# A change to a kernel

A Trainium2 kernel in raw Bass. Each change is traced through the code before it is run; then its result is given, and at the end why.

## The inputs

From the reference program:

~~~python
kernel_name = 'mk_adj_preln_d4_adj_r2_356be4'
~~~

The reference program's inputs, by name, type and shape:

~~~text
x: float32 [2048, 512]
adj: float32 [2048, 2048]
L0_gnn_W_seq: float32 [512, 512]
L0_gnn_a1: float32 [32]
L0_gnn_a2: float32 [32]
L0_gnn_W_out: float32 [512, 512]
L0_gnn_b_out: float32 [512]
L1_gnn_W: float32 [8, 512, 64]
L1_gnn_a1: float32 [8, 64]
L1_gnn_a2: float32 [8, 64]
L1_gnn_W1: float32 [256, 512]
L1_gnn_b1: float32 [256]
L1_gnn_W2: float32 [128, 256]
L1_gnn_b2: float32 [128]
L1_gnn_W3: float32 [256, 128]
L1_gnn_b3: float32 [256]
L1_gnn_W4: float32 [512, 256]
L1_gnn_b4: float32 [512]
L2_gnn_adj_scaling_factor: float32 []
L2_gnn_weight: float32 [512, 512]
L2_gnn_wgt_alpha: float32 []
L2_gnn_act_alpha: float32 []
L2_gnn_act_alpha2: float32 []
~~~

## The kernel

This version passes the check below. Parts that the changes do not touch are left out, as marked.

~~~python
from contextlib import ExitStack, contextmanager
import numpy as np
import concourse.bass as bass
from concourse import mybir
ALU = mybir.AluOpType
ACT = mybir.ActivationFunctionType
AXX = mybir.AxisListType.X
dt = mybir.dt
F32, F16, BF16, U8, I8, I32, FP8 = dt.float32, dt.float16, dt.bfloat16, dt.uint8, dt.int8, dt.int32, dt.float8e4
ds = bass.ds
P = 128
N, D = 2048, 512
NT = N // P
KT = D // P
CH = 4
NC = NT // CH
CW = CH * P
BANK = 512
MAGIC = 1.5 * 2.0 ** 23
EDGE = 64.0
VSCALE = 16.0
LO = 2048.0
EPS = 1e-5
SLOPE = 0.2
@contextmanager
def every(eng, start, end, step):
    with eng.Fori(start // step, end // step) as r:
        yield step * r
def passed(eng, sem):
    eng.sem_inc(sem, 1)
class Ring:
    def __init__(self, sem, depth):
        self.sem, self.depth = sem, depth
    def fill(self, eng):
        eng.sem_inc(self.sem, self.depth)
    def free(self, eng, t):
        eng.wait_ge(self.sem, t + 1)
    def over(self, eng, t):
        eng.wait_ge(self.sem, t + 1 + self.depth)
class Chain:
    def __init__(self, eng, sem, start=0):
        self.eng, self.sem, self.count = eng, sem, start
    def __call__(self, ins):
        ins.then_inc(self.sem, 1)
        self.count = self.count + 1
        self.eng.wait_ge(self.sem, self.count)
SEMS = []
def release(nc):
    nc.clear_and_free_semaphores(list(SEMS))
    SEMS.clear()
    nc.all_engine_barrier()
def scope(nc, ctx):
    def sb(name, shape, dtype):
        return ctx.enter_context(nc.sbuf_tensor(name, shape, dtype))
    def pb(name, shape, dtype=F32):
        return ctx.enter_context(nc.psum_tensor(name, shape, dtype))
    def sem(name):
        SEMS.append(nc.alloc_semaphore(name))
        return SEMS[-1]
    return sb, pb, sem
def prepare(nc, k):
    with ExitStack() as ctx:
        sb, pb, sem = scope(nc, ctx)
# ... lines 64 to 81 left out
        def _(sp):
            sp.dma_start(wt[:], k.w2.rearrange("(k p) n -> p k n", p=P)).then_inc(w_in, 16)
            for i, ap in enumerate((k.s_adj, k.s_wgt, k.s_act, k.s_act2)):
                sp.dma_start(k.scal[:, i:i + 1], ap.unsqueeze(0).to_broadcast([P, 1])).then_inc(sc_in, 16)
            for s in range(4):
                sp.dma_start(stage[s][:], k.adj[s * P:(s + 1) * P, :]).then_inc(adj_in[s], 16)
# ... lines 88 to 90 left out
            for i in range(2):
                for j in range(2):
                    sp.dma_start(av[:, 2 * i + j, :], k.a[i][j].unsqueeze(0).to_broadcast([P, D])).then_inc(wl_in, 16)
            with sp.Fori(1, NC) as c:
                for s in range(CH):
# ... lines 96 to 121 left out
            def tile(c, s, first):
                act.wait_ge(adj_in[s], 16 * c + 16)
                if not (first and s < 2):
                    act.wait_ge(a8_out[s % 2], 32 * c + 16 * (s // 2))
                act.activation(a8[s % 2][:], stage[s][:], ACT.Copy, scale=EDGE,
                               accum_out=k.rowcnt[:, ds(4 * c + s, 1)]).then_inc(made, 1)
# ... lines 128 to 154 left out
        def _(dve):
# ... lines 156 to 161 left out
            did(dve.tensor_scalar(st[:, 1:2], adj_ps[:, 7, 0:1], 1.0 / (D * D), None, ALU.mult))
            did(dve.tensor_scalar(wflat, wflat, st[:, 1:2], None, ALU.subtract))
            dve.wait_ge(wtot, 2)
            did(dve.tensor_scalar(st[:, 3:4], adj_ps[:, 7, 1:2], 1.0 / (D * D - 1), None, ALU.mult))
            dve.wait_ge(asteps, 2)
            did(dve.reciprocal(st[:, 5:6], st[:, 4:5]))
            dve.wait_ge(sc_in, 64)
            did(dve.reciprocal(st[:, 6:7], k.scal[:, 1:2]))
            did(dve.tensor_scalar(wflat, wflat, st[:, 5:6], st[:, 6:7], ALU.mult, ALU.mult))
            did(dve.tensor_scalar(wflat, wflat, 1.0, -1.0, ALU.min, ALU.max))
# ... lines 172 to 175 left out
            for i in range(2):
                H = k.heads[i]
                for j in range(2):
                    did(dve.tensor_tensor(prod[:], wl[i][:], av[:, 2 * i + j, :].unsqueeze(1).to_broadcast([P, KT, D]),
                                          ALU.mult))
                    for f in range(KT):
# ... lines 182 to 186 left out
            with dve.Fori(0, NC) as c:
                for s in range(CH):
                    dve.wait_ge(turned, 4 * c + (s + 1))
                    dve.tensor_scalar(k.AT8[:, :, ds(512 * c + 128 * s, P)],
                                      adj_ps[:, (s % 2) * 4:(s % 2) * 4 + 4, :].rearrange("p b (j r) -> p (b j) r", r=P),
                                      EDGE, None, ALU.mult).then_inc(taken.sem, 1)
            for q in range(NC):
                dve.wait_ge(cnt, q + 1)
                dve.tensor_scalar(k.empty[:, q * CW:(q + 1) * CW], adj_ps[:, q, :], 0.0, EDGE, ALU.is_equal,
                                  ALU.mult).then_inc(emp, 1)
            dve.wait_ge(emp, NC)
# ... lines 198 to 202 left out
def flip_empty(dve, k):
    a = k.AT8[:].bitcast(I32)
    e = k.empty[:].bitcast(I32).unsqueeze(1).to_broadcast([P, NT, N // 4])
    return dve.tensor_tensor(a, a, e, ALU.bitwise_xor)
def ln_stats_all(dve, k, s_stat):
    for t in range(NT):
        dve.bn_stats(k.bn6[:, t, :], k.X[:, t, :]).then_inc(s_stat, 1)
    for t in range(NT):
        dve.wait_ge(s_stat, t + 1)
        dve.bn_aggr(k.mv[:, t, :], k.bn6[:, t, :])
def ln_finish(k, act, dve, s_var, s_sd, did=None):
    if act is not None:
        act.wait_ge(s_var, 1)
        act.activation(k.sd[:], k.rv[:], ACT.Sqrt).then_inc(s_sd, 1)
        return
    dve.tensor_scalar(k.rv[:], k.mv[:, :, 1], EPS, None, ALU.add).then_inc(s_var, 1)
    dve.wait_ge(s_sd, 1)
    did(dve.reciprocal(k.rstd[:], k.sd[:]))
    newton(dve, did, k.rstd[:], k.rv[:], k.sd[:])
    did(dve.scalar_tensor_tensor(k.nmr[:], k.mv[:, :, 0], -1.0, k.rstd[:], ALU.mult, ALU.mult))
def newton(dve, did, r, v, tmp):
    did(dve.tensor_tensor(tmp, r, r, ALU.mult))
    did(dve.tensor_tensor(tmp, tmp, v, ALU.mult))
    did(dve.tensor_scalar(tmp, tmp, -0.5, 1.5, ALU.mult, ALU.add))
    did(dve.tensor_tensor(r, r, tmp, ALU.mult))
LN_STEPS = 6
def project(nc, k, i):
    H = k.heads[i]
    with ExitStack() as ctx:
        sb, pb, sem = scope(nc, ctx)
# ... lines 233 to 247 left out
        def _(sp):
            sp.dma_start(w[:], k.w[i].rearrange("(k p) n -> p k n", p=P)).then_inc(w_in, 16)
        @block.scalar
        def _(act):
# ... lines 252 to 254 left out
            def norm(c, s, first):
                t = 4 * c + s
                if not (first and s < 2):
                    act.wait_ge(t_done, t - 1)
                act.activation(h[s % 2][:], k.X[:, ds(t, 1), :].rearrange("p t n -> p (t n)"), ACT.Relu,
                               bias=k.nmr[:, ds(t, 1)], scale=k.rstd[:, ds(t, 1)]).then_inc(h_ready, 1)
            def values(c, s):
                t = 4 * c + s
                act.wait_ge(v_ready, t + 1)
                act.activation(k.V[:, ds(t, 1), :].rearrange("p t n -> p (t n)"), psV[s % 2][:], ACT.Copy).then_inc(v_taken.sem, 1)
            def chunk(c, first):
                for s in range(CH):
                    norm(c, s, first)
                    if s:
                        values(c, s - 1)
                values(c, CH - 1)
# ... lines 271 to 274 left out
        def _(dve):
# ... lines 276 to 278 left out
            def chunk(c, b):
                for s in range(CH):
                    t = 4 * c + s
                    dve.wait_ge(t_done, t + 1)
                    if s == 0 and not (isinstance(c, int) and c < 2):
                        dve.wait_ge(r_ready, c - 1)
                    dve.tensor_copy(hT[b][:, :, s * P:(s + 1) * P], psT[s % 2][:]).then_inc(hT_taken.sem, 1)
# ... lines 286 to 309 left out
            def turn(c, s):
                t = 4 * c + s
                pe.wait_ge(h_ready, t + 1)
                hT_taken.free(pe, t)
                for f in range(KT):
                    last = pe.transpose(psT[s % 2][:, f, :], h[s % 2][:, f * P:(f + 1) * P], k.ident[:])
                last.then_inc(t_done, 1)
            def values(c, s, b):
                t = 4 * c + s
                hT_taken.over(pe, t)
                v_taken.free(pe, t)
                for f in range(KT):
                    last = pe.matmul(psV[s % 2][:], hT[b][:, f, s * P:(s + 1) * P], w[:, f, :], start=(f == 0), stop=(f == KT - 1))
                last.then_inc(v_ready, 1)
# ... lines 324 to 341 left out
def factors(nc, k, i):
    H = k.heads[i]
    with ExitStack() as ctx:
        sb, pb, sem = scope(nc, ctx)
# ... lines 346 to 356 left out
        def _(sp):
            sp.dma_start(k.a_dram[0:H, :], k.arow[0:H, :]).then_inc(s_o, 16)
            sp.wait_ge(s_o, 16)
        @block.gpsimd
        def _(pool):
            pool.memset(f4[:], 0.0).then_inc(s_z, 1)
            pool.memset(f2[:], 0.0).then_inc(s_z, 1)
        @block.vector
        def _(dve):
# ... lines 366 to 375 left out
            dve.wait_ge(s_t, 1)
            dve.tensor_copy(k.bc[:, :, :, 0:H], ps2[:].rearrange("p t (q r) -> p q t r", q=2)[:, :, :, 0:H])
            for q in range(2):
                dve.wait_ge(s_t, 2)
                dve.tensor_copy(k.rc[:, q, :, 0:H], ps4[:, :, 32 * q:32 * q + H])
                dve.tensor_scalar(k.cc[:, q, :, 0:H], ps4[:, :, 64 + 32 * q:64 + 32 * q + H], VSCALE, None, ALU.mult)
        @block.scalar
        def _(act):
            act.wait_ge(s_z, 1)
            act.wait_ge(s_d, 3)
            act.activation(f4[64:64 + H, :], k.brow[0:H, :], ACT.Exp, bias=mx[:, 1:2]).then_inc(s_e, 1)
            act.activation(f4[96:96 + H, :], k.brow[0:H, :], ACT.Exp, bias=mx[:, 2:3], scale=SLOPE).then_inc(s_e, 1)
            act.wait_ge(s_d, 6)
            act.activation(f4[0:H, :], t1[:], ACT.Exp).then_inc(s_e, 1)
            act.activation(f4[32:32 + H, :], t2[:], ACT.Exp).then_inc(s_e, 1)
        @block.tensor
        def _(pe):
            pe.wait_ge(s_b, 2)
            for t in range(NT):
                last = pe.transpose(ps2[:, t, :], f2[:, t * P:(t + 1) * P], k.ident[0:64, 0:64])
            last.then_inc(s_t, 1)
            pe.wait_ge(s_e, 4)
            for t in range(NT):
                last = pe.transpose(ps4[:, t, :], f4[:, t * P:(t + 1) * P], k.ident[:])
            last.then_inc(s_t, 1)
def attend(nc, k, i):
    H = k.heads[i]
    DH = D // H
    W = DH + 1
    U = 2
    HW = N // U
    IT = HW // P
    G = 4
    GT = NT // G
    on_dve = k.on_dve[i]
    LAST = U * H
    with ExitStack() as ctx:
        sb, pb, sem = scope(nc, ctx)
        neg = [sb(f"neg{i}_{u}", [P, NT, HW], U8) for u in range(U)]
        pos = [sb(f"pos{i}_{u}", [P, NT, HW], U8) for u in range(U)]
        abc = [sb(f"abc{i}_{u}", [P, HW], F32) for u in range(U)]
        pair = [sb(f"pair{i}_{b}", [P, NT, 2, 2, W], F16) for b in range(2)]
        vf = sb(f"vf{i}", [P, NT, 2, W], F32)
        raw = [sb(f"raw{i}_{u}", [P, IT, 2, 2, W], F32) for u in range(U)]
        tot = sb(f"tot{i}", [P, IT, W], F32)
        inv = sb(f"inv{i}", [P, IT, 1], F32)
        ps = pb(f"att_ps{i}", [P, IT, BANK])
        a_in = [sem(f"a_in{i}_{u}") for u in range(U)]
        act_cmp, dve_cmp, cut, masks = (sem(f"{n}{i}") for n in ("act_cmp", "dve_cmp", "cut", "masks"))
        act_passed, pe_passed = sem(f"act_passed{i}"), sem(f"pe_passed{i}")
        rows_done = sem(f"rows_done{i}")
        out_ps = Ring(sem(f"out_ps{i}"), G)
        merged, summed, inverted, stored = (sem(f"{n}{i}") for n in ("merged", "summed", "inverted", "stored"))
        scaled, v_scaled, v_hi, v_rest, v_lo = (sem(f"{n}{i}") for n in ("scaled", "v_scaled", "v_hi", "v_rest", "v_lo"))
        block = ctx.enter_context(nc.Block())
        def started(n, lag=0):
            return not isinstance(n, int) or n >= lag
        def running(n, lag=0):
            return not isinstance(n, int) or lag <= n < LAST + lag
        @block.sync
        def _(sp):
            def load(n, j, head):
                u = j % U
                if started(n, U):
                    sp.wait_ge(masks, G * (n - 1))
                sp.dma_start(abc[u][:], k.a_dram[ds(head, 1), u * HW:(u + 1) * HW].to_broadcast([P, HW])).then_inc(a_in[u], 16)
            for n in range(4):
                load(n, n, n // 2)
            with every(sp, 2, H, 2) as h0:
                for j in range(4):
                    load(2 * h0 + j, j, h0 + j // 2)
        @block.scalar
        def _(act):
            def hi(h, b):
                act.wait_ge(v_scaled, h + 1)
                if started(h, 2):
                    act.wait_ge(rows_done, G * (2 * h - 2))
                act.activation(pair[b][:, :, :, 0, :], vf[:], ACT.Copy).then_inc(v_hi, 1)
            def step(n, j, h, head):
                u = j % U
                for g in range(G):
                    if running(n):
                        if g == 0:
                            act.wait_ge(a_in[u], 16 * head + 16)
                            if started(n, U):
                                act.wait_ge(rows_done, G * (n - 1))
                                passed(act, act_passed)
                        for jt in range(g * GT + on_dve[g], (g + 1) * GT):
                            last = act.activation(neg[u][:, jt, :].bitcast(I8), abc[u][:], ACT.Sign,
                                                  bias=k.bc[:, 0, jt, ds(head, 1)])
                        last.then_inc(act_cmp, 1)
                    if running(n, 1):
                        act.wait_ge(rows_done, G * (n - 1) + g + 1)
                        if g == 0 and started(n, 3):
                            act.wait_ge(summed, n - 2)
                        act.activation(raw[1 - u][:, 2 * g:2 * g + 2].rearrange("p t s l w -> p t (s l w)"),
                                       ps[:, 2 * g:2 * g + 2, 0:4 * W], ACT.Copy).then_inc(out_ps.sem, 1)
                    if g == 1 and u == 0 and running(n) and h:
                        hi(head + 1, 1 - j // 2)
            out_ps.fill(act)
            hi(0, 0)
            run(act, step, H)
        @block.vector
        def _(dve):
            def lo(h, b):
                dve.wait_ge(v_rest, h + 1)
                dve.tensor_scalar(pair[b][:, :, :, 1, :], vf[:], LO, None, ALU.mult).then_inc(v_lo, 1)
            def step(n, j, h, head):
                u = j % U
                nb, pbuf = neg[u][:].bitcast(I32), pos[u][:].bitcast(I32)
                at = k.AT8[:].bitcast(I32)[:, :, u * HW // 4:(u + 1) * HW // 4]
                def complement(g):
                    sl = slice(g * GT, (g + 1) * GT)
                    dve.wait_ge(cut, G * n + g + 1)
                    dve.tensor_tensor(pbuf[:, sl], nb[:, sl], at[:, sl], ALU.bitwise_xor).then_inc(masks, 1)
                if running(n, 2):
                    out_ps.over(dve, G * (n - 2) + G - 1)
                    r = raw[u][:].rearrange("p t s l w -> p (t s) l w")
                    dve.scalar_tensor_tensor(r[:, :, 0, :], r[:, :, 1, :], 1.0 / LO, r[:, :, 0, :], ALU.mult,
                                             ALU.add).then_inc(merged, 1)
                for g in range(G):
                    if running(n):
                        if g == 0:
                            dve.wait_ge(a_in[u], 16 * head + 16)
                            if started(n, U):
                                dve.wait_ge(rows_done, G * (n - 1))
                        for jt in range(g * GT, g * GT + on_dve[g]):
                            last = dve.tensor_scalar(neg[u][:, jt, :], abc[u][:], k.bc[:, 1, jt, ds(head, 1)], EDGE,
                                                     ALU.is_lt, ALU.mult)
                        last.then_inc(dve_cmp, 1)
                        if g:
                            complement(g - 1)
                        dve.wait_ge(dve_cmp, G * n + g + 1)
                        dve.wait_ge(act_cmp, G * n + g + 1)
                        sl = slice(g * GT, (g + 1) * GT)
                        dve.tensor_tensor(nb[:, sl], nb[:, sl], at[:, sl], ALU.bitwise_and).then_inc(cut, 1)
                    if g == 2 and running(n, 2):
                        dve.wait_ge(summed, n - 1)
                        if started(n, 3):
                            dve.wait_ge(stored, n - 2)
                        dve.reciprocal(inv[:], tot[:, :, DH:W]).then_inc(inverted, 1)
                if running(n):
                    complement(G - 1)
                    if u == 0 and h:
                        lo(head + 1, 1 - j // 2)
            lo(0, 0)
            run(dve, step, H)
        @block.gpsimd
        def _(pool):
            def scale(h):
                if started(h, 1):
                    pool.wait_ge(v_lo, h)
                for s in range(2):
                    col = k.cc[:, s, :, ds(h, 1)]
                    pool.tensor_tensor(vf[:, :, s, 0:DH], k.V[:, :, ds(h * DH, DH)], col.to_broadcast([P, NT, DH]), ALU.mult)
                    last = pool.tensor_copy(vf[:, :, s, DH:W], col)
                last.then_inc(v_scaled, 1)
            def rest(h, b):
                pool.wait_ge(v_hi, h + 1)
                pool.tensor_tensor(vf[:], vf[:], pair[b][:, :, :, 0, :], ALU.subtract).then_inc(v_rest, 1)
            def step(n, j, h, head):
                u = j % U
                if u == 0 and running(n) and h:
                    scale(head + 1)
                if running(n, 2):
                    prev = head - 1
                    r = raw[u]
                    pool.wait_ge(merged, n - 1)
                    for s in range(2):
                        last = pool.tensor_tensor(r[:, :, s, 0, :], r[:, :, s, 0, :],
                                                  k.rc[:, s, u * IT:(u + 1) * IT, ds(prev, 1)].to_broadcast([P, IT, W]), ALU.mult)
                    last.then_inc(scaled, 1)
                    pool.wait_ge(scaled, n - 1)
                    pool.tensor_tensor(tot[:], r[:, :, 0, 0, :], r[:, :, 1, 0, :], ALU.add).then_inc(summed, 1)
                if u == 0 and running(n) and h:
                    rest(head + 1, 1 - j // 2)
                if running(n, 2):
                    pool.wait_ge(inverted, n - 1)
                    pool.tensor_tensor(k.V[:, u * IT:(u + 1) * IT, ds(prev * DH, DH)], tot[:, :, 0:DH],
                                       inv[:].to_broadcast([P, IT, DH]), ALU.mult).then_inc(stored, 1)
            scale(0)
            rest(0, 0)
            run(pool, step, H)
        @block.tensor
        def _(pe):
            with every(pe, 0, H, 2) as h0:
                for j in range(4):
                    u, b, h = j % U, j // U, h0 + j // U
                    n = 2 * h0 + j
                    pe.wait_ge(v_hi, h + 1)
                    pe.wait_ge(v_lo, h + 1)
                    pe.wait_ge(masks, G * n + G)
                    for t in range(IT):
                        if t % 2 == 0:
                            out_ps.free(pe, G * n + t // 2)
                            passed(pe, pe_passed)
                        for c in range(NT):
                            for s, m in enumerate((pos[u], neg[u])):
                                last = pe.matmul(ps[:, t, 2 * W * s:2 * W * (s + 1)], m[:, c, t * P:(t + 1) * P].bitcast(FP8),
                                                 pair[b][:, c, s].rearrange("p l w -> p (l w)"),
                                                 start=(c == 0 and s == 0), stop=(c == NT - 1), skip_group_check=True)
                        if t % 2:
                            last.then_inc(rows_done, 1)
def run(eng, step, H):
    for n in range(4):
        step(n, n, True, n // 2)
    with every(eng, 2, H - 2, 2) as h0:
        for j in range(4):
            step(2 * h0 + j, j, True, h0 + j // 2)
    for n in range(2 * H - 4, 2 * H + 2):
        step(n, n % 4, n // 2 + 1 < H, n // 2)
def finish0(nc, k):
    with ExitStack() as ctx:
        sb, pb, sem = scope(nc, ctx)
        w = sb("wout", [P, KT, D], F32)
        bias = sb("bout", [P, D], F32)
        o = [sb(f"o0_{s}", [P, D], F32) for s in range(2)]
        oT = [sb(f"o0T_{s}", [P, KT, P], F32) for s in range(2)]
        z = [sb(f"z0_{s}", [P, D], F32) for s in range(2)]
        e = [sb(f"e0_{s}", [P, D], F32) for s in range(2)]
        psT = [pb(f"o_psT{s}", [P, KT, P]) for s in range(2)]
        psO = [pb(f"o_psO{s}", [P, D]) for s in range(2)]
        w_in, x_in, x_out = sem("o_w_in"), sem("o_x_in"), sem("o_x_out")
        o_copied, t_done, p_done, z_made, m_made, x_made, st_made = (
            sem(f"o_{n}") for n in ("copied", "turned", "product", "z", "m", "x", "stats"))
        r_made = sem("o_r")
        oT_taken, e_taken = Ring(sem("o_T_taken"), 2), Ring(sem("o_e_taken"), 2)
        block = ctx.enter_context(nc.Block())
        @block.sync
        def _(sp):
            sp.dma_start(w[:], k.w_out.rearrange("(k p) n -> p k n", p=P)).then_inc(w_in, 16)
            sp.dma_start(bias[:], k.b_out.unsqueeze(0).to_broadcast([P, D])).then_inc(w_in, 16)
            sp.dma_start(k.X[:], k.x.rearrange("(t p) n -> p t n", p=P)).then_inc(x_in, 16)
            with sp.Fori(0, NC) as c:
                sp.wait_ge(x_made, 4 * c + 4)
                sp.dma_start(k.x1_dram[ds(CW * c, CW), :].rearrange("(t p) n -> p t n", p=P),
                             k.X[:, ds(4 * c, 4), :]).then_inc(x_out, 16)
            sp.wait_ge(x_out, 16 * NC)
        @block.gpsimd
        def _(pool):
            def tile(c, s, first):
                t = 4 * c + s
                if not (first and s < 2):
                    pool.wait_ge(t_done, t - 1)
                pool.tensor_copy(o[s % 2][:], k.V[:, ds(t, 1), :].rearrange("p t n -> p (t n)")).then_inc(o_copied, 1)
            for s in range(CH):
                tile(0, s, True)
            with pool.Fori(1, NC) as c:
                for s in range(CH):
                    tile(c, s, False)
        @block.tensor
        def _(pe):
            pe.wait_ge(w_in, 32)
            def turn(c, s):
                t = 4 * c + s
                pe.wait_ge(o_copied, t + 1)
                oT_taken.free(pe, t)
                for f in range(KT):
                    last = pe.transpose(psT[s % 2][:, f, :], o[s % 2][:, f * P:(f + 1) * P], k.ident[:])
                last.then_inc(t_done, 1)
            def product(c, s):
                t = 4 * c + s
                oT_taken.over(pe, t)
                z_free(pe, c, s)
                for f in range(KT):
                    last = pe.matmul(psO[s % 2][:], oT[s % 2][:, f, :], w[:, f, :], start=(f == 0), stop=(f == KT - 1))
                last.then_inc(p_done, 1)
            def z_free(pe, c, s):
                if not (isinstance(c, int) and s < 2):
                    pe.wait_ge(z_made, 4 * c + (s - 1))
            def chunk(c):
                turn(c, 0)
                for s in range(CH):
                    if s + 1 < CH:
                        turn(c, s + 1)
                    product(c, s)
# ... lines 652 to 655 left out
        def _(act):
            oT_taken.fill(act)
            e_taken.fill(act)
            def expo(c, s):
                t = 4 * c + s
                act.wait_ge(m_made, t + 1)
                act.activation(e[s % 2][:], e[s % 2][:], ACT.Exp).then_inc(e_taken.sem, 1)
            def chunk(c, first):
                for s in range(CH):
                    t = 4 * c + s
                    act.wait_ge(t_done, t + 1)
                    if not (first and s < 2):
                        act.wait_ge(p_done, t - 1)
                    act.activation(oT[s % 2][:], psT[s % 2][:], ACT.Copy).then_inc(oT_taken.sem, 1)
                    if s:
                        expo(c, s - 1)
                expo(c, CH - 1)
# ... lines 673 to 698 left out
def aggregate(dve, k, st_made):
    dve.wait_ge(st_made, NT)
    for t in range(NT):
        dve.bn_aggr(k.mv[:, t, :], k.bn6[:, t, :])
def finish1(nc, k):
    with ExitStack() as ctx:
        sb, pb, sem = scope(nc, ctx)
# ... lines 706 to 727 left out
        RELUS = 5
        STEPS = 4
        @block.sync
        def _(sp):
            for dst, src in ((w1[:], k.m_w1.rearrange("(k p) n -> p k n", p=P)), (w2[:], k.m_w2.rearrange("(k p) n -> p k n", p=P)),
                             (w3[:], k.m_w3), (w4[:], k.m_w4.rearrange("(k p) n -> p k n", p=P)), (b1[:], k.m_b1),
                             (b2[:], k.m_b2), (b3[:], k.m_b3), (b4[:], k.m_b4.unsqueeze(0).to_broadcast([P, D]))):
                sp.dma_start(dst, src).then_inc(w_in, 16)
            sp.dma_start(k.X[:], k.x1_dram[:].rearrange("(t p) n -> p t n", p=P)).then_inc(x_in, 16)
        @block.vector
        def _(dve):
            dve.wait_ge(w_in, 128)
            dve.wait_ge(x_in, 16)
            def enc(c, s, first):
# ... lines 742 to 749 left out
                dve.wait_ge(e_made, t + 1)
                if not (first and s < 2):
                    dve.wait_ge(t_done, t - 1)
                dve.scalar_tensor_tensor(en[s % 2][:], q, -1.0, a, ALU.add, ALU.add).then_inc(en_made, 1)
                dve.wait_ge(t_done, t + 1)
                if s == 0 and not first:
                    dve.wait_ge(relu, RELUS * c - 3)
                dve.tensor_copy(eT[:, :, s * P:(s + 1) * P], psT[s % 2][:]).then_inc(eT_made, 1)
            def out(c, s):
                t = 4 * c + s
                x = k.X[:, ds(t, 1), :].rearrange("p t n -> p (t n)")
                dve.wait_ge(p_done, t + 1)
                dve.tensor_tensor(z[:], psO[s][:], b4[:], ALU.add).then_inc(z_made, 1)
                dve.wait_ge(z_made, t + 1)
                dve.tensor_tensor(x, x, z[:], ALU.add).then_inc(x_made, 1)
                dve.wait_ge(x_made, t + 1)
                dve.bn_stats(k.bn6[:, ds(t, 1), :].rearrange("p t n -> p (t n)"), x).then_inc(st_made, 1)
# ... lines 767 to 778 left out
            def expo(c, s):
                act.wait_ge(steps, STEPS * (4 * c + s) + 3)
                act.activation(e[s % 2][:], e[s % 2][:], ACT.Exp).then_inc(e_made, 1)
            def relus(c):
                for r, (dst, bias) in enumerate(((o1[:, 0, :], b1[:, 0:1]), (o1[:, 1, :], b1[:, 1:2]), (o2[:], b2[:]),
                                                 (o3[:, 0, :], b3[:, 0:1]), (o3[:, 1, :], b3[:, 1:2]))):
                    act.wait_ge(layer, RELUS * c + r + 1)
                    act.activation(dst, psM[(r + 1) % 2][:] if r > 1 else psM[r][:], ACT.Relu, bias=bias).then_inc(relu, 1)
# ... lines 787 to 795 left out
        def _(pe):
            pe.wait_ge(w_in, 128)
            def turns(c):
                for s in range(CH):
                    t = 4 * c + s
                    pe.wait_ge(en_made, t + 1)
                    if s >= 2 or not isinstance(c, int):
                        pe.wait_ge(eT_made, t - 1)
                    for f in range(KT):
                        last = pe.transpose(psT[s % 2][:, f, :], en[s % 2][:, f * P:(f + 1) * P], k.ident[:])
                    last.then_inc(t_done, 1)
            def mlp(c):
                pe.wait_ge(eT_made, 4 * c + 4)
                for r in range(2):
                    if not (isinstance(c, int) and c == 0):
                        pe.wait_ge(relu, RELUS * c)
                    for f in range(4):
# ... lines 813 to 822 left out
                for s in range(CH):
                    t = 4 * c + s
                    if not (isinstance(c, int) and c == 0):
                        pe.wait_ge(z_made, t - 3)
                    for f in range(2):
# ... lines 828 to 834 left out
def support(nc, k):
    with ExitStack() as ctx:
        sb, pb, sem = scope(nc, ctx)
# ... lines 838 to 849 left out
        def _(dve):
# ... lines 851 to 857 left out
            def quant(c, s, first):
                t = 4 * c + s
                a = h[s % 2][:]
                did = Chain(dve, h_steps, 2 * t)
                dve.wait_ge(h_ready, t + 1)
                did(dve.tensor_scalar(a, a, sc[:, 10:11], 1.0, ALU.mult, ALU.min))
                did(dve.tensor_scalar(a, a, 15.0, MAGIC, ALU.mult, ALU.add))
                if not (first and s < 2):
                    dve.wait_ge(t_done, t - 1)
                dve.tensor_scalar(xq[s % 2][:], a, -MAGIC, None, ALU.add).then_inc(x_ready, 1)
            def supp(c, s):
                t = 4 * c + s
                a = y[s % 2][:]
                did = Chain(dve, y_steps, 2 * t)
                dve.wait_ge(s_done, t + 1)
                dve.tensor_scalar(a, psS[s % 2][:], sc[:, 4:5], sc[:, 5:6], ALU.mult, ALU.mult).then_inc(y_first, 1)
                dve.wait_ge(y_first, t + 1)
                did(dve.tensor_scalar(a, a, 0.0, sc[:, 11:12], ALU.max, ALU.mult))
                did(dve.tensor_scalar(a, a, 1.0, 15.0, ALU.min, ALU.mult))
                dve.tensor_scalar(k.Q[:, ds(t, 1), :].rearrange("p t n -> p (t n)"), a, MAGIC, -MAGIC, ALU.add, ALU.add)
            def chunk(c, first):
                quant(c, 0, first)
                for s in range(CH):
                    if s + 1 < CH:
                        quant(c, s + 1, first)
                    supp(c, s)
# ... lines 884 to 888 left out
        def _(act):
            ln_finish(k, act, None, s_var, s_sd)
            act.wait_ge(s_ln, LN_STEPS)
            def norm(c, s, first):
                t = 4 * c + s
                if not (first and s < 2):
                    act.wait_ge(x_ready, t - 1)
                act.activation(h[s % 2][:], k.X[:, ds(t, 1), :].rearrange("p t n -> p (t n)"), ACT.Relu,
                               bias=k.nmr[:, ds(t, 1)], scale=k.rstd[:, ds(t, 1)]).then_inc(h_ready, 1)
            def take(c, s, first):
                t = 4 * c + s
                act.wait_ge(t_done, t + 1)
                if not (first and s < 2):
                    act.wait_ge(s_done, t - 1)
                act.activation(qT[s % 2][:], psT[s % 2][:, :, 0:P], ACT.Copy).then_inc(qT_made, 1)
            def chunk(c, first):
                norm(c, 0, first)
                for s in range(CH):
                    if s + 1 < CH:
                        norm(c, s + 1, first)
                    take(c, s, first)
            chunk(0, True)
            with act.Fori(1, NC) as c:
                chunk(c, False)
        @block.tensor
        def _(pe):
            def tile(c, s, first):
                t = 4 * c + s
                pe.wait_ge(x_ready, t + 1)
                if not (first and s < 2):
                    pe.wait_ge(qT_made, t - 1)
                for f in range(KT):
                    last = pe.transpose(psT[s % 2][:, f, 0:P], xq[s % 2][:, f * P:(f + 1) * P], k.identb[:])
                last.then_inc(t_done, 1)
                pe.wait_ge(qT_made, t + 1)
                if not (first and s < 2):
                    pe.wait_ge(y_first, t - 1)
                for f in range(KT):
# ... lines 927 to 933 left out
ZS = 1024.0
YS = 32.0
def propagate(nc, k):
    with ExitStack() as ctx:
        sb, pb, sem = scope(nc, ctx)
        S8 = sb("S8", [P, NT, N], U8)
        I4 = sb("I4", [P, P], FP8)
        Z = k.V[:].bitcast(F16).rearrange("p t (m n) -> p t m n", m=2)
        junkb = sb("junkb", [P, N], BF16)
        Y = sb("Y", [P, NT, 2, D], F16)
# ... lines 944 to 949 left out
        bn = sb("l_bn", [P, 2, 6], F32)
        ps = pb("l_ps", [P, 8, BANK])
        a_in = [sem(f"l_a_in{q}") for q in range(4)]
        names = ("sum_dve", "diag", "deg", "deg_steps", "col", "prod", "x", "ln", "sd", "h", "z", "zhi", "zlo", "i4", "taken")
        summed, diag, deg_made, deg_steps, c_made, p_done, x_made, ln, sd_made, h_made, z_made, z_hi, z_lo, i4, taken = (
            sem(f"l_{n}") for n in names)
        s_out, root, s_scal, pe_passed, dve_passed = (sem(f"l_{n}") for n in ("out", "root", "scal", "pe_passed", "dve_passed"))
        block = ctx.enter_context(nc.Block())
        LNS = 9
        @block.sync
        def _(sp):
            for q in range(4):
                sp.dma_start(S8[:, 4 * q:4 * q + 4, :], k.a8_dram[q * CW:(q + 1) * CW, :].rearrange("(t p) n -> p t n", p=P)).then_inc(a_in[q], 16)
            with sp.Fori(0, NT) as t:
                sp.wait_ge(taken, 2 * NT + t + 1)
                sp.dma_start(k.out[ds(P * t, P), :], k.X[:, ds(t, 1), :].rearrange("p t n -> p (t n)")).then_inc(s_out, 16)
            sp.wait_ge(s_out, 16 * NT)
        def flat(x, t):
            return x[:, ds(t, 1)].rearrange("p t n -> p (t n)")
        @block.gpsimd
        def _(pool):
            def columns(r, t, s, src, first):
                if not (first and s < 2):
                    pool.wait_ge(p_done, NT * r + t - 1)
                pool.tensor_copy(col[s % 2][:].bitcast(I32), src[:].bitcast(I32)[:, :, ds(t * 32, 32)]).then_inc(c_made, 1)
            for s in range(2):
                columns(0, s, s, k.AT8, True)
            with every(pool, 2, NT, 2) as t:
                for s in range(2):
                    columns(0, t + s, s, k.AT8, False)
            pool.wait_ge(diag, NT)
            with every(pool, 0, NT, 2) as t:
                for s in range(2):
                    columns(1, t + s, s, S8, False)
            with every(pool, 0, NT, 2) as t:
                for s in range(2):
                    columns(2, t + s, s, k.AT8, False)
        @block.tensor
        def _(pe):
            def product(r, t, s, moving, halves):
                bank = 4 * (s % 2)
                pe.wait_ge(c_made, NT * r + t + 1)
                if not (isinstance(t, int) and r == 0 and t < 2):
                    pe.wait_ge(taken, NT * r + t - 1)
                passed(pe, pe_passed)
                for c in range(NT):
                    for m in range(halves):
                        last = pe.matmul(ps[:, bank, :], col[s % 2][:, c, :].bitcast(FP8), moving(c, m),
                                         start=(c == 0 and m == 0), stop=(c == NT - 1 and m == halves - 1))
                last.then_inc(p_done, 1)
            for s in range(2):
# ... lines 1001 to 1013 left out
        def _(act):
            for t in range(NT):
                act.wait_ge(diag, t + 1)
                if t:
                    act.wait_ge(deg_made, t)
                act.activation(junkb[:], S8[:, t, :].bitcast(FP8), ACT.Copy, accum_out=deg[:, t:t + 1]).then_inc(deg_made, 1)
            act.wait_ge(deg_steps, 2)
            act.activation(dt_[:], dinv[:], ACT.Sqrt).then_inc(root, 1)
            def first(t, s):
                act.wait_ge(ln, LNS * t + 3)
                act.activation(sd[:, s:s + 1], vr[:, s:s + 1], ACT.Sqrt).then_inc(sd_made, 1)
                act.wait_ge(ln, LNS * t + LNS)
                act.activation(zf[s][:], flat(k.X, t), ACT.Relu, bias=nm[:, s:s + 1], scale=rs[:, s:s + 1]).then_inc(h_made, 1)
                act.wait_ge(z_made, t + 1)
                act.activation(Z[:, ds(t, 1), 0, :].rearrange("p t n -> p (t n)"), zf[s][:], ACT.Copy).then_inc(z_hi, 1)
            with every(act, 0, NT, 2) as t:
                for s in range(2):
                    first(t + s, s)
            with every(act, 0, NT, 2) as t:
                for s in range(2):
                    act.wait_ge(taken, NT + t + (s + 1))
                    act.activation(Y[:, ds(t + s, 1), 0, :].rearrange("p t n -> p (t n)"), zf[s][:], ACT.Copy).then_inc(z_hi, 1)
        @block.vector
        def _(dve):
            dve.tensor_scalar(I4[:], k.ident[:], 4.0, None, ALU.mult, saturate=False).then_inc(i4, 1)
            for t in range(NT):
                dve.wait_ge(a_in[t // 4], 16)
                dve.tensor_tensor(S8[:, t, :].bitcast(FP8), S8[:, t, :].bitcast(FP8), k.AT8[:, t, :].bitcast(FP8), ALU.add, saturate=False).then_inc(summed, 1)
                if t == 0:
                    dve.wait_ge(i4, 1)
                dve.wait_ge(summed, t + 1)
                b = S8[:, t, t * P:(t + 1) * P].bitcast(FP8)
                dve.tensor_tensor(b, b, I4[:], ALU.add, saturate=False).then_inc(diag, 1)
# ... lines 1047 to 1051 left out
            did(dve.tensor_copy(deg[:], dinv[:]))
            did(dve.reciprocal(dinv[:], dt_[:]))
            newton(dve, did, dinv[:], deg[:], dt_[:])
            did(dve.tensor_tensor(dinv[:], dinv[:], zero_if[:], ALU.mult))
            did(dve.tensor_scalar(dm[:], dinv[:], ZS, None, ALU.mult))
            did(dve.tensor_scalar(fac[:], dinv[:], YS / (4 * ZS), None, ALU.mult))
            def rest(t, s, where):
                dve.wait_ge(z_hi, t + 1)
                dve.tensor_tensor(where[0], zf[s][:], where[1], ALU.subtract).then_inc(z_lo, 1)
            def first(t, s):
                did = Chain(dve, ln, LNS * t)
                x = flat(k.X, t)
                dve.wait_ge(p_done, t + 1)
                dve.tensor_scalar(zf[s][:], ps[:, 4 * s, :], k.scal[:, 7:8], k.scal[:, 6:7], ALU.mult, ALU.mult).then_inc(taken, 1)
                dve.wait_ge(taken, t + 1)
                dve.tensor_tensor(x, x, zf[s][:], ALU.add).then_inc(x_made, 1)
# ... lines 1068 to 1073 left out
                dve.wait_ge(sd_made, t + 1)
                did(dve.reciprocal(rs[:, s:s + 1], sd[:, s:s + 1]))
                newton(dve, did, rs[:, s:s + 1], vr[:, s:s + 1], tm[:, s:s + 1])
                did(dve.scalar_tensor_tensor(nm[:, s:s + 1], mv[:, s, 0:1], -1.0, rs[:, s:s + 1], ALU.mult, ALU.mult))
# ... lines 1078 to 1084 left out
                    first(t + s, s)
            with every(dve, 0, NT, 2) as t:
                for s in range(2):
                    dve.wait_ge(p_done, NT + t + (s + 1))
                    dve.tensor_scalar(zf[s][:], ps[:, 4 * s, :], fac[:, ds(t + s, 1)], None, ALU.mult).then_inc(taken, 1)
                    dve.wait_ge(z_hi, NT + t + (s + 1))
                    dve.tensor_tensor(Y[:, ds(t + s, 1), 1, :].rearrange("p t n -> p (t n)"), zf[s][:],
                                      Y[:, ds(t + s, 1), 0, :].rearrange("p t n -> p (t n)"), ALU.subtract).then_inc(z_lo, 1)
            with every(dve, 0, NT, 2) as t:
                for s in range(2):
                    x = flat(k.X, t + s)
                    dve.wait_ge(p_done, 2 * NT + t + (s + 1))
                    dve.scalar_tensor_tensor(x, ps[:, 4 * s, :], 0.5 / YS, x, ALU.mult, ALU.add).then_inc(taken, 1)
class Kept:
    pass
INPUTS = ["x", "adj", "W0", "a0_0", "a0_1", "w_out", "b_out", "W1", "a1_0", "a1_1", "m_w1", "m_b1", "m_w2", "m_b2",
          "m_w3", "m_b3", "m_w4", "m_b4", "s_adj", "w2", "s_wgt", "s_act", "s_act2"]
def program(nc, args, out):
    SEMS.clear()
    k = Kept()
    k.x, k.adj, k.w = args["x"], args["adj"], [args["W0"], args["W1"]]
    k.a = [[args["a0_0"], args["a0_1"]], [args["a1_0"], args["a1_1"]]]
    k.w_out, k.b_out = args["w_out"], args["b_out"]
    k.m_w1, k.m_w2, k.m_w3, k.m_w4 = (args[f"m_w{i}"] for i in range(1, 5))
    k.m_b1, k.m_b2, k.m_b3, k.m_b4 = (args[f"m_b{i}"] for i in range(1, 5))
    k.s_adj, k.s_wgt, k.s_act, k.s_act2, k.w2 = args["s_adj"], args["s_wgt"], args["s_act"], args["s_act2"], args["w2"]
    k.out = out
    k.heads = (16, 8)
    HM = max(k.heads)
    k.on_dve = ((2, 1, 2, 1), (2, 1, 2, 2))
    k.a8_dram = nc.dram_tensor("a8_dram", [N, N], U8, kind="Internal").ap()
    k.x1_dram = nc.dram_tensor("x1_dram", [N, D], F32, kind="Internal").ap()
    k.a_dram = nc.dram_tensor("a_dram", [HM, N], F32, kind="Internal").ap()
    with ExitStack() as ctx:
        sb, pb, sem = scope(nc, ctx)
        k.ident, k.ones = sb("ident", [P, P], F32), sb("ones", [P, P], F32)
        k.identb = sb("identb", [P, P], BF16)
        k.AT8 = sb("AT8", [P, NT, N], U8)
        k.empty = sb("empty", [P, N], U8)
        k.ecol = sb("ecol", [P, 2 * NT], F32)
        k.rowcnt = sb("rowcnt", [P, NT], F32)
        k.wq = sb("wq", [P, KT, D], BF16)
        k.wab = sb("wab", [P, 2, KT, 64], F32)
        k.scal = sb("scal", [P, 12], F32)
        k.bn6 = sb("bn6", [P, NT, 6], F32)
        k.mv = sb("mv", [P, NT, 2], F32)
        k.rv, k.sd, k.rstd, k.nmr = (sb(n, [P, NT], F32) for n in ("rv", "sd", "rstd", "nmr"))
        k.meanV = sb("meanV", [P, D], F32)
        k.rc = sb("rc", [P, 2, NT, HM], F32)
        k.cc = sb("cc", [P, 2, NT, HM], F32)
        k.bc = sb("bc", [P, 2, NT, HM], F32)
        k.V = sb("V", [P, NT, D], F32)
        for i in range(2):
            with ExitStack() as rows:
                sr = scope(nc, rows)[0]
                k.X = sr(f"X_{i}", [P, NT, D], F32)
                k.arow, k.brow = sr(f"arow{i}", [HM, N], F32), sr(f"brow{i}", [HM, N], F32)
                if i == 0:
                    prepare(nc, k)
                else:
                    finish0(nc, k)
# ... lines 1146 to 1154 left out
def kernel(**inputs):
# ... lines 1156 to 1159 left out
    lay = {
        "x": g["x"], "adj": g["adj"], "W0": g["L0_gnn_W_seq"],
        "a0_0": np.tile(g["L0_gnn_a1"], H0), "a0_1": np.tile(g["L0_gnn_a2"], H0),
# ... lines 1163 to 1172 left out
    for n in INPUTS:
        a = np.ascontiguousarray(lay[n])
        arrays[f"in_{n}"] = a
        args[n] = nc.dram_tensor(f"in_{n}", a.shape, mybir.dt.from_np(a.dtype), kind="ExternalInput").ap()
    out = nc.dram_tensor("out_0", (N, D), F32, kind="ExternalOutput").ap()
    program(nc, args, out)
    return run_bass_kernel_spmd(nc, [arrays], core_ids=[0]).results[0]["out_0"]
~~~

## The check

Each version is built for the chip and then run in the instruction-level simulator with its race detector on. The run must end, and the outputs must be finite and agree with the reference within bounds. A version can fail by a data race, a semaphore race, a deadlock, NaN or inf, wrong values, a read of memory that it has not written, or a refusal by the build. The simulator fills memory that was never written with NaN and refuses most reads of bytes that still belong to an earlier tile.

## Change 1, to the kernel above

~~~diff
--- before.py
+++ after.py
@@ -451,6 +451,12 @@
                 if started(h, 2):
                     act.wait_ge(rows_done, G * (2 * h - 2))
                 act.activation(pair[b][:, :, :, 0, :], vf[:], ACT.Copy).then_inc(v_hi, 1)
+            def take(n, m, g, u):
+                act.wait_ge(rows_done, G * m + g + 1)
+                if g == 0 and started(n, 3):
+                    act.wait_ge(summed, m - 1)
+                act.activation(raw[u][:, 2 * g:2 * g + 2].rearrange("p t s l w -> p t (s l w)"),
+                               ps[:, 2 * g:2 * g + 2, 0:4 * W], ACT.Copy).then_inc(out_ps.sem, 1)
             def step(n, j, h, head):
                 u = j % U
                 for g in range(G):
@@ -464,12 +470,10 @@
                             last = act.activation(neg[u][:, jt, :].bitcast(I8), abc[u][:], ACT.Sign,
                                                   bias=k.bc[:, 0, jt, ds(head, 1)])
                         last.then_inc(act_cmp, 1)
-                    if running(n, 1):
-                        act.wait_ge(rows_done, G * (n - 1) + g + 1)
-                        if g == 0 and started(n, 3):
-                            act.wait_ge(summed, n - 2)
-                        act.activation(raw[1 - u][:, 2 * g:2 * g + 2].rearrange("p t s l w -> p t (s l w)"),
-                                       ps[:, 2 * g:2 * g + 2, 0:4 * W], ACT.Copy).then_inc(out_ps.sem, 1)
+                    if g < 2 and running(n, 2):
+                        take(n, n - 2, g + 2, u)
+                    if g >= 2 and running(n, 1):
+                        take(n, n - 1, g - 2, 1 - u)
                     if g == 1 and u == 0 and running(n) and h:
                         hi(head + 1, 1 - j // 2)
             out_ps.fill(act)
@@ -484,40 +488,48 @@
                 u = j % U
                 nb, pbuf = neg[u][:].bitcast(I32), pos[u][:].bitcast(I32)
                 at = k.AT8[:].bitcast(I32)[:, :, u * HW // 4:(u + 1) * HW // 4]
+                def cutting(g):
+                    sl = slice(g * GT, (g + 1) * GT)
+                    dve.wait_ge(dve_cmp, G * n + g + 1)
+                    dve.wait_ge(act_cmp, G * n + g + 1)
+                    dve.tensor_tensor(nb[:, sl], nb[:, sl], at[:, sl], ALU.bitwise_and).then_inc(cut, 1)
                 def complement(g):
+                    if g in k.on_pool[i]:
+                        return
                     sl = slice(g * GT, (g + 1) * GT)
                     dve.wait_ge(cut, G * n + g + 1)
                     dve.tensor_tensor(pbuf[:, sl], nb[:, sl], at[:, sl], ALU.bitwise_xor).then_inc(masks, 1)
+                if running(n):
+                    for g in range(G + 2):
+                        if g == 0:
+                            dve.wait_ge(a_in[u], 16 * head + 16)
+                            if started(n, U):
+                                dve.wait_ge(rows_done, G * (n - 1))
+                        if g < G:
+                            for jt in range(g * GT, g * GT + on_dve[g]):
+                                last = dve.tensor_scalar(neg[u][:, jt, :], abc[u][:], k.bc[:, 1, jt, ds(head, 1)], EDGE,
+                                                         ALU.is_lt, ALU.mult)
+                            last.then_inc(dve_cmp, 1)
+                        if g == 1 and running(n, 3):
+                            invert(n)
+                        if 1 <= g <= G:
+                            cutting(g - 1)
+                        if g >= 2:
+                            complement(g - 2)
+                        if g == 3 and u == 0 and h:
+                            lo(head + 1, 1 - j // 2)
+                elif running(n, 3):
+                    invert(n)
                 if running(n, 2):
                     out_ps.over(dve, G * (n - 2) + G - 1)
                     r = raw[u][:].rearrange("p t s l w -> p (t s) l w")
                     dve.scalar_tensor_tensor(r[:, :, 0, :], r[:, :, 1, :], 1.0 / LO, r[:, :, 0, :], ALU.mult,
                                              ALU.add).then_inc(merged, 1)
-                for g in range(G):
-                    if running(n):
-                        if g == 0:
-                            dve.wait_ge(a_in[u], 16 * head + 16)
-                            if started(n, U):
-                                dve.wait_ge(rows_done, G * (n - 1))
-                        for jt in range(g * GT, g * GT + on_dve[g]):
-                            last = dve.tensor_scalar(neg[u][:, jt, :], abc[u][:], k.bc[:, 1, jt, ds(head, 1)], EDGE,
-                                                     ALU.is_lt, ALU.mult)
-                        last.then_inc(dve_cmp, 1)
-                        if g:
-                            complement(g - 1)
-                        dve.wait_ge(dve_cmp, G * n + g + 1)
-                        dve.wait_ge(act_cmp, G * n + g + 1)
-                        sl = slice(g * GT, (g + 1) * GT)
-                        dve.tensor_tensor(nb[:, sl], nb[:, sl], at[:, sl], ALU.bitwise_and).then_inc(cut, 1)
-                    if g == 2 and running(n, 2):
-                        dve.wait_ge(summed, n - 1)
-                        if started(n, 3):
-                            dve.wait_ge(stored, n - 2)
-                        dve.reciprocal(inv[:], tot[:, :, DH:W]).then_inc(inverted, 1)
-                if running(n):
-                    complement(G - 1)
-                    if u == 0 and h:
-                        lo(head + 1, 1 - j // 2)
+            def invert(n):
+                dve.wait_ge(summed, n - 2)
+                if started(n, 4):
+                    dve.wait_ge(stored, n - 3)
+                dve.reciprocal(inv[:], tot[:, :, DH:W]).then_inc(inverted, 1)
             lo(0, 0)
             run(dve, step, H)
         @block.gpsimd
@@ -537,21 +549,33 @@
                 u = j % U
                 if u == 0 and running(n) and h:
                     scale(head + 1)
-                if running(n, 2):
-                    prev = head - 1
-                    r = raw[u]
-                    pool.wait_ge(merged, n - 1)
+                if running(n, 3):
+                    v = 1 - u
+                    prev = head - 1 - v
+                    r = raw[v]
+                    pool.wait_ge(merged, n - 2)
                     for s in range(2):
                         last = pool.tensor_tensor(r[:, :, s, 0, :], r[:, :, s, 0, :],
-                                                  k.rc[:, s, u * IT:(u + 1) * IT, ds(prev, 1)].to_broadcast([P, IT, W]), ALU.mult)
+                                                  k.rc[:, s, v * IT:(v + 1) * IT, ds(prev, 1)].to_broadcast([P, IT, W]), ALU.mult)
                     last.then_inc(scaled, 1)
-                    pool.wait_ge(scaled, n - 1)
+                    pool.wait_ge(scaled, n - 2)
                     pool.tensor_tensor(tot[:], r[:, :, 0, 0, :], r[:, :, 1, 0, :], ALU.add).then_inc(summed, 1)
+                for g in k.on_pool[i]:
+                    if running(n):
+                        sl = slice(g * GT, (g + 1) * GT)
+                        pool.wait_ge(cut, G * n + g + 1)
+                        pool.tensor_tensor(pos[u][:].bitcast(I32)[:, sl],
+                                           k.AT8[:].bitcast(I32)[:, sl, u * HW // 4:(u + 1) * HW // 4],
+                                           neg[u][:].bitcast(I32)[:, sl], ALU.subtract).then_inc(masks, 1)
+                    if g == k.on_pool[i][0]:
+                        finish(n, u, h, head, j)
+            def finish(n, u, h, head, j):
                 if u == 0 and running(n) and h:
                     rest(head + 1, 1 - j // 2)
-                if running(n, 2):
-                    pool.wait_ge(inverted, n - 1)
-                    pool.tensor_tensor(k.V[:, u * IT:(u + 1) * IT, ds(prev * DH, DH)], tot[:, :, 0:DH],
+                if running(n, 3):
+                    v = 1 - u
+                    pool.wait_ge(inverted, n - 2)
+                    pool.tensor_tensor(k.V[:, v * IT:(v + 1) * IT, ds((head - 1 - v) * DH, DH)], tot[:, :, 0:DH],
                                        inv[:].to_broadcast([P, IT, DH]), ALU.mult).then_inc(stored, 1)
             scale(0)
             rest(0, 0)
@@ -582,7 +606,7 @@
     with every(eng, 2, H - 2, 2) as h0:
         for j in range(4):
             step(2 * h0 + j, j, True, h0 + j // 2)
-    for n in range(2 * H - 4, 2 * H + 2):
+    for n in range(2 * H - 4, 2 * H + 3):
         step(n, n % 4, n // 2 + 1 < H, n // 2)
 def finish0(nc, k):
     with ExitStack() as ctx:
@@ -1112,6 +1136,7 @@
     k.heads = (16, 8)
     HM = max(k.heads)
     k.on_dve = ((2, 1, 2, 1), (2, 1, 2, 2))
+    k.on_pool = ((1, 3), (3,))
     k.a8_dram = nc.dram_tensor("a8_dram", [N, N], U8, kind="Internal").ap()
     k.x1_dram = nc.dram_tensor("x1_dram", [N, D], F32, kind="Internal").ap()
     k.a_dram = nc.dram_tensor("a_dram", [HM, N], F32, kind="Internal").ap()
~~~

### Trace

1. Hunks in order.
 - ACT gains `take(n, m, g, u)`. It evacuates `ps` banks 2g and 2g+1 into `raw[u]`; the second half of a step's rows now moves one step later.
 - DVE gains `cutting`. `complement` skips the groups in `k.on_pool[i]`, the loop runs to `G + 2`, `lo` moves to g == 3, the merge moves to the step's end, and `invert` lags by 3.
 - Pool's merge and store lag by 3. Pool now writes `pos[u]` by `ALU.subtract` and increments `masks`. `finish` holds `rest` and the store.
 - `run` gains step 2H+2.
 - `k.on_pool = ((1, 3), (3,))`.

2. ACT takes. Does every group of every step get taken exactly once? Step m has groups 0 and 1 taken at n = m+1 with g = 2, 3, through `take(n, n - 1, g - 2, 1 - u)`. Groups 2 and 3 are taken at n = m+2 with g = 0, 1, through `take(n, n - 2, g + 2, u)`.
 - The order is (m,0),(m,1) in step m+1, then (m,2),(m,3) in step m+2, then (m+1,0). `out_ps` therefore counts in the order PE fills.
 - For m = 2H-1, the last takes come at n = 2H+1, within `running(n, 2)` (n < LAST+2). The counts agree.

3. Reuse of `raw`. `raw[0]` for m = 2 is first written at n = 3, g = 2, after `act.wait_ge(summed, m - 1)`, which is `summed` ≥ 1. Pool raises `summed` to 1 at n = 3 after reading `raw[0]` of m = 0. For n = 2, m = 1, `raw[1]` is fresh. The wait closes it. DVE's merge of m at n = m+2 waits `out_ps.over(dve, G * (n - 2) + G - 1)`, which is the (m,3) take.

4. Indices of the lagged Pool work.
 - n = 3: u = 1, v = 0, head = 1, so `prev` = 0, and m = 0 belongs to head 0.
 - n = 4: u = 0, v = 1, head = 2, so `prev` = 0, and m = 1 belongs to head 0.
 - n = 2H+2: u = 0, v = 1, head = H+1, so `prev` = H-1, the last row half.
 - `inv` is guarded by `stored` ≥ n-3, and `tot` by Pool's own wait on `inverted` in the previous step, for DVE's read, and by `pool.wait_ge(scaled, n - 2)`, for Pool's own earlier store. These are right.

5. Pool's operands. `pos`, `AT8` and `neg` are in SBUF, int32 views of shape [128, 4, 256]. Each byte of `neg` is either the matching byte of `at` or 0, so an exact integer subtraction has no borrow and equals the xor. The Trainium skill's GPSIMD page states exactness for an int32 add; it does not say so for subtract. This remains uncertain and is not a finding.

6. `masks` now has two producers. Can PE's `pe.wait_ge(masks, G * n + G)` be met without Pool? Layer i = 0, step 0:
 - DVE increments for groups 0 and 2, Pool for 1 and 3.
 - DVE's `lo(1, 1)` at g == 3 waits `v_rest` ≥ 2, which Pool raises in `rest(1, 1)` after its group 1 mask, so group 1 is ordered.
 - Pool's group 3 follows `cut` ≥ 4. DVE then does complement(2) and enters step 1, which has no `rows_done` wait since `started(1, 2)` is false, and no `invert`.
 - ACT's step 1 comparisons for g = 0 and 1 also do not depend on PE.
 - DVE's complement(0) of step 1 can thus be the fourth increment while Pool's group 3 write is pending.

 From n = 3, `invert` waits `summed`, which Pool issues after the previous step's masks, so the ambiguity belongs to the first steps. By cost, DVE has several more [128,1024]-sized instructions to finish before that increment, so the usual timing puts Pool first. No line orders them, however. It is a possible semaphore race, with a `pos[0]` race behind it.

7. Waiting cycles in layer 0. At step 0, Pool does `scale(1)`, waits `cut` ≥ 2, does its group 1 mask, then calls `finish` because `g == k.on_pool[i][0]` with value 1. `rest` waits `v_hi` ≥ 2. ACT issues `hi(1, 1)` at g == 1, needing only `v_scaled` ≥ 2.
 - DVE has issued cutting(1) at loop index 2, before `lo` at index 3. `v_rest` arrives and `lo` completes.
 - A middle trip, n = 4: `invert` at index 1 waits `summed` ≥ 2, which Pool raises at the start of its step 4 from `merged` ≥ 2, posted at the end of DVE step 3. There is no cycle.

8. The same in layer 1, where `on_pool[1]` is `(3,)`. The first and only g is 3, so `finish`, and with it `rest`, comes after `pool.wait_ge(cut, G * n + g + 1)`, which at n = 0 is `cut` ≥ 4. What does DVE do before posting the fourth cut?
 - Index 1: cutting(0), `cut` = 1.
 - Index 2: cutting(1), `cut` = 2, then complement(0).
 - Index 3: cutting(2), `cut` = 3, complement(1), then `if g == 3 and u == 0 and h: lo(head + 1, 1 - j // 2)`.
 - `lo(1, 1)` executes `dve.wait_ge(v_rest, h + 1)`, which is `v_rest` ≥ 2.
 - Index 4 would issue cutting(3), but it stands behind that wait on the same queue.

9. Can anything else raise `v_rest` or `cut`? `v_rest` is incremented only in `rest`. The prologue's `rest(0, 0)` gives 1, and the second comes from `finish` in step 0, behind `cut` ≥ 4. `cut` is incremented only in `cutting`, on DVE. DVE holds at `v_rest` = 1 and Pool holds at `cut` = 3. Step 0 passes h = True and u = 0, so both branches are taken. The cycle does not depend on timing.

10. Does the rest of the chip rescue it? PE waits `v_lo` ≥ 1, already met by `lo(0, 0)`, then `masks` ≥ 4. At that point `masks` has complement(0) and complement(1), so 2. ACT can run into step 1 but stops at `rows_done` ≥ 1. Nothing there posts `cut` or `v_rest`. All queues halt.

11. Weighing. The lagged evacuation, indices and lengthened tail hold together. Layer 0's `masks` count can be met by the wrong increment in the first steps, a fault that is possible but normally out-timed. In layer 1, DVE's `lo` and Pool's `rest` wait on each other on every schedule, because `finish` follows group 3 while `lo` precedes cutting(3). The forecast is a hang in the second attention layer, with a semaphore race on `masks` as the alternative if the detector reports it earlier.

Verdict before the run: it deadlocks (chance of passing: 3 in 100).

### Result

The version failed with a semaphore race.

~~~text
SemaphoreRace: DVE (I-1612) increments semaphore 146:masks0 from 4 to 5 and is not ordered after SP (I-1032)'s wait for it >= 4, which can be met by Pool (I-2108) (incremented it to 4) and also by this update: on hardware the wait may pass after either.
~~~

## Trying a fix

Step 6: both DVE (I-1612) and Pool (I-2108) raise `masks0`, so SP (I-1032)'s wait for 4, like PE's, can count the wrong producer. Each producer needs its own semaphore. Steps 8 and 9's layer 1 cycle remains; `lo` must follow `cutting(3)`.

~~~diff
--- before.py
+++ after.py
@@ -410,4 +410,6 @@
     on_dve = k.on_dve[i]
     LAST = U * H
+    POOLED = len(k.on_pool[i])
+    OWN = G - POOLED
     with ExitStack() as ctx:
         sb, pb, sem = scope(nc, ctx)
@@ -422,5 +424,6 @@
         ps = pb(f"att_ps{i}", [P, IT, BANK])
         a_in = [sem(f"a_in{i}_{u}") for u in range(U)]
-        act_cmp, dve_cmp, cut, masks = (sem(f"{n}{i}") for n in ("act_cmp", "dve_cmp", "cut", "masks"))
+        act_cmp, dve_cmp, cut, masks, pool_masks = (
+            sem(f"{n}{i}") for n in ("act_cmp", "dve_cmp", "cut", "masks", "pool_masks"))
         act_passed, pe_passed = sem(f"act_passed{i}"), sem(f"pe_passed{i}")
         rows_done = sem(f"rows_done{i}")
@@ -438,5 +441,5 @@
                 u = j % U
                 if started(n, U):
-                    sp.wait_ge(masks, G * (n - 1))
+                    sp.wait_ge(masks, OWN * (n - 1))
                 sp.dma_start(abc[u][:], k.a_dram[ds(head, 1), u * HW:(u + 1) * HW].to_broadcast([P, HW])).then_inc(a_in[u], 16)
             for n in range(4):
@@ -517,5 +520,5 @@
                         if g >= 2:
                             complement(g - 2)
-                        if g == 3 and u == 0 and h:
+                        if g == G and u == 0 and h:
                             lo(head + 1, 1 - j // 2)
                 elif running(n, 3):
@@ -567,5 +570,5 @@
                         pool.tensor_tensor(pos[u][:].bitcast(I32)[:, sl],
                                            k.AT8[:].bitcast(I32)[:, sl, u * HW // 4:(u + 1) * HW // 4],
-                                           neg[u][:].bitcast(I32)[:, sl], ALU.subtract).then_inc(masks, 1)
+                                           neg[u][:].bitcast(I32)[:, sl], ALU.subtract).then_inc(pool_masks, 1)
                     if g == k.on_pool[i][0]:
                         finish(n, u, h, head, j)
@@ -589,5 +592,6 @@
                     pe.wait_ge(v_hi, h + 1)
                     pe.wait_ge(v_lo, h + 1)
-                    pe.wait_ge(masks, G * n + G)
+                    pe.wait_ge(masks, OWN * n + OWN)
+                    pe.wait_ge(pool_masks, POOLED * n + POOLED)
                     for t in range(IT):
                         if t % 2 == 0:
~~~

PE now waits for each producer's own count. SP needs only DVE's: `complement(2)` follows `cutting(3)`, which waited for every comparison that reads `abc`. With `lo` at index G, the fourth `cut` is posted before DVE waits for `v_rest`, so layer 1 can move. The remaining risks are Pool's int32 `ALU.subtract`, whose words span 25 bits and would round in fp32, and a hidden ordering fault in the lagged work. A pass is the likelier outcome. Chance of passing: 73 in 100.

The patched version passed the check.

The run shows that counting each producer alone cures the race, and that the patched queues end with right values, Pool's `ALU.subtract` included, though not on a chip. "Each producer needs its own semaphore" is stricter than the rule: a wait that holds DVE's next increment until Pool's last mask of the step is counted would also order the two. No run isolated the `lo` hunk. It gives up the earlier place of `lo` in layer 0 too, where no cycle stood. SP's wait holds for these `on_pool` values; with `(2, 3)`, DVE's last `complement` would precede `cutting(3)`, so `cut` is the sounder count.

## Why change 1 failed

An increment that a wait did not count is safe if ordered after that wait, or after the increments that it counted. Before the change DVE alone raised `masks`, so queue order gave the second. After it, DVE's `complement(0)` of step 1 in layer 0 follows neither SP's wait for 4 nor Pool's group 3 increment, which that wait counted.

For SP an early pass is harmless: step 0's comparisons precede its last `cut`, hence DVE's step 1. PE could pass before Pool has written group 3 of `pos[0]`. Whether a chip's timing ever does so is not run.

The trace in hindsight. Step 6 found the two producers and the right pair, group 3 on Pool against `complement(0)` of step 1, but only at PE's wait. No step visited SP's `load`, whose `sp.wait_ge(masks, G * (n - 1))` is the wait reported.

Step 11 went wrong. It ranked the race below the layer 1 hang as "normally out-timed", on step 6's ground that "the usual timing puts Pool first". The message faults the missing order although Pool did come first, so costs were no defence. Layer 0's attention also runs before layer 1's, so its fault is met first. Step 6's own "No line orders them" and `for i in range(2):` showed both, though the call of `attend` itself stands in lines left out.

The cycle of steps 8 and 9 stands in the changed code, but no run reached it. The patched version does not have it, since `lo` now comes after `cutting(3)`.

To carry over. When part of a job moves to a second engine, list every wait on the semaphore it increments, on all queues. If an increment that one of those waits does not count can stand in for one that it counts, and is ordered neither after that wait nor after the increments that it counts, expect a failure in the first block that runs it, whatever the instruction costs suggest.
